# Rescheduling the per-chunk residual, layer-norm and projection work inside phase 1 of a two-layer GNN kernel

A Trainium2 kernel in raw Bass, reviewed for correctness before it was run.

## The reference

~~~python
import numpy as np
import jax
import jax.numpy as jnp
def _softmax(x, axis=-1):
    return jax.nn.softmax(x, axis=axis)
def _gelu(x):
    return jax.nn.gelu(x, approximate=True)
def _silu(x):
    return jax.nn.silu(x)
def _sigmoid(x):
    return jax.nn.sigmoid(x)
def _layernorm(x, axis=-1, eps=1e-05):
    m = jnp.mean(x, axis=axis, keepdims=True)
    v = jnp.var(x, axis=axis, keepdims=True)
    return (x - m) / jnp.sqrt(v + eps)
def _scatter_add(tgt, idx, src, axis=0):
    return tgt.at[idx].add(src)
def _segment_sum(src, seg, n):
    return jax.ops.segment_sum(src, seg, n)
kernel_name = 'mk_adj_preln_d2_adj_r2_4e5a16'
def setup_inputs(seed: int=0):
    np.random.seed(seed)
    _w = jnp.asarray
    def _rec_inputs():
        import jax
        import jax.numpy as jnp
        _gk = jax.random.key(seed)
        x = -0.000929 + 1 * jax.random.normal(jax.random.fold_in(_gk, 1), (8192, 128), jnp.float32)
        _w = (1.0 + jnp.arange(8192, dtype=jnp.float32)) ** (-0.5)
        _w = _w / _w.mean()
        _pij = jnp.clip(0.000488281 * _w[:, None] * _w[None, :], 0.0, 1.0)
        _a = jax.random.uniform(jax.random.fold_in(_gk, 2), (8192, 8192)) < _pij
        _a = jnp.logical_or(_a, jnp.eye(8192, dtype=bool))
        _af = _a.astype(jnp.float32)
        _af = _af * jax.random.uniform(jax.random.fold_in(_gk, 3), (8192, 8192), jnp.float32, 0.05, 1)
        adj = _af
        return (x, adj)
    x, adj = _rec_inputs()
    def _L0_gnn_setup():
        import jax, jax.numpy as jnp
        import numpy as np
        CUTOFF = 0.5
        key = jax.random.key(seed)
        k_z, k_d, k_w, k_mu, k_sg = jax.random.split(key, 5)
        N, D_IN, D_OUT = (4096, 128, 128)
        z = jax.random.normal(k_z, (N, D_IN), dtype=jnp.float32)
        dist_matrix = jax.random.uniform(k_d, (N, N), dtype=jnp.float32)
        W = jax.random.normal(k_w, (D_IN, D_OUT), dtype=jnp.float32)
        B = jnp.zeros((D_OUT,), dtype=jnp.float32)
        mu = jax.random.normal(k_mu, (1,), dtype=jnp.float32)
        sigma = jax.random.normal(k_sg, (1,), dtype=jnp.float32)
        return {'z': z, 'dist_matrix': dist_matrix, 'W': W, 'B': B, 'mu': mu, 'sigma': sigma}
    _L0_gnn_all = _L0_gnn_setup()
    _L0_gnn_in = {k: v for k, v in _L0_gnn_all.items() if k in ('W', 'B', 'mu', 'sigma')}
    del _L0_gnn_all
    def _L1_gnn_setup():
        import jax, jax.numpy as jnp
        import numpy as np
        N = 4096
        C_IN = 128
        C_OUT = 128
        key = jax.random.key(seed)
        k1, k2, k3, k4 = jax.random.split(key, 4)
        x = jax.random.normal(k1, (N, C_IN), dtype=jnp.float32)
        adj = jax.random.uniform(k2, (N, N), dtype=jnp.float32)
        mask = jax.random.uniform(k3, (N, N), dtype=jnp.float32)
        W = jax.random.normal(k4, (C_OUT, C_IN), dtype=jnp.float32) * (1.0 / np.sqrt(C_IN))
        return {'x': x, 'adj': adj, 'mask': mask, 'W': W}
    _L1_gnn_all = _L1_gnn_setup()
    _L1_gnn_in = {k: v for k, v in _L1_gnn_all.items() if k in ('W',)}
    del _L1_gnn_all
    return {'x': x, 'adj': adj, 'L0_gnn_W': _L0_gnn_in['W'], 'L0_gnn_B': _L0_gnn_in['B'], 'L0_gnn_mu': _L0_gnn_in['mu'], 'L0_gnn_sigma': _L0_gnn_in['sigma'], 'L1_gnn_W': _L1_gnn_in['W']}
def reference(x, adj, L0_gnn_W, L0_gnn_B, L0_gnn_mu, L0_gnn_sigma, L1_gnn_W):
    import jax
    import jax.numpy as jnp
    def _L0_gnn_ref(z, dist_matrix, W, B, mu, sigma):
        import jax, jax.numpy as jnp
        import numpy as np
        CUTOFF = 0.5
        N = dist_matrix.shape[0]
        h = z @ W + B
        mask = (dist_matrix < CUTOFF) & ~jnp.eye(N, dtype=bool)
        r = jnp.where(mask, dist_matrix, 1.0)
        sens = jnp.exp(-(1.0 / r - 1.0 / mu[0]) ** 2 / (2.0 * sigma[0] ** 2))
        S = jnp.where(mask, sens, 0.0)
        return S @ h
    def _L1_gnn_ref(x, adj, mask, W):
        import jax, jax.numpy as jnp
        import numpy as np
        N = 4096
        C_IN = 128
        C_OUT = 128
        n = adj.shape[0]
        adj_eff = adj * mask + jnp.eye(n, dtype=adj.dtype)
        h = jnp.einsum('nc,oc->no', x, W)
        return jnp.matmul(adj_eff, h)
    h = jnp.maximum(_layernorm(x, axis=-1), 0.0)
    x = x + _L0_gnn_ref(h, adj, L0_gnn_W, L0_gnn_B, L0_gnn_mu, L0_gnn_sigma)
    h = jnp.maximum(_layernorm(x, axis=-1), 0.0)
    x = x + _L1_gnn_ref(h, adj, adj, L1_gnn_W)
    return x
_drawn_inputs = setup_inputs
def setup_inputs(seed=0):
    import zlib
    import numpy as np
    out = dict(_drawn_inputs(seed))
    spreads = {'L0_gnn_B': (0.0, 0.8)}
    factors = {'L0_gnn_W': 7.581}
    for name, (base, spread) in spreads.items():
        noise = np.random.default_rng([zlib.crc32(name.encode()), seed]).standard_normal(out[name].shape)
        drawn = base * np.exp(spread * noise) if base else spread * noise
        out[name] = jnp.asarray(drawn.astype(out[name].dtype))
    for name, factor in factors.items():
        out[name] = (out[name] * factor).astype(out[name].dtype)
    return out
~~~

## The kernel before

This version passed the check below.

~~~python
from contextlib import ExitStack
import concourse.bass as bass
from concourse import mybir
ALU = mybir.AluOpType
ACT = mybir.ActivationFunctionType
F32 = mybir.dt.float32
F32R = mybir.dt.float32r
P = 128
D = 128
N = 8192
CHUNK = 512
NC = N // CHUNK
G = CHUNK // P
TILE = G * CHUNK
GROUP = 4
NG = NC // GROUP
A_RING = 4
S_RING = 8
Q_RING = 2
R_RING = 4
DIAG = CHUNK + P
LN_EPS = 1e-5
CUTOFF = 0.5
TINY = 2.0 ** -60
def order_of(s):
    with_l2, without = iter(range(GROUP * s)), iter(range(GROUP * s, NC))
    n = GROUP * s
    return [next(with_l2) if (i + 1) * n // NC > i * n // NC else next(without) for i in range(NC)]
ORDER = [order_of(s) for s in range(NG)]
WITH_EXTRAS = (1, 2)
EXTRA_AFTER = (2, 6, 10, 14)
def items_of(s):
    items = []
    for i, J in enumerate(ORDER[s]):
        items.append((J, i))
        if s in WITH_EXTRAS and i in EXTRA_AFTER:
            items.append((GROUP * (s - 1) + EXTRA_AFTER.index(i), None))
    return items
ITEMS = [items_of(s) for s in range(NG)]
LOADS = [len(items) for items in ITEMS]
LOAD_BASE = [GROUP * sum(LOADS[:s]) for s in range(NG + 1)]
PLACE = [[items.index((J, i)) for i, J in enumerate(ORDER[s])] for s, items in enumerate(ITEMS)]
OWN_RANK = [[sum(i is not None for _, i in items[:p]) for p in range(len(items) + 1)]
            for items in ITEMS]
L2_RANK = [[sum(i is None or J < GROUP * s for J, i in items[:p]) for p in range(len(items) + 1)]
           for s, items in enumerate(ITEMS)]
L2_N = [ranks[-1] for ranks in L2_RANK]
L2_BASE = [GROUP * sum(L2_N[:s]) for s in range(NG + 1)]
PH1 = NC * NC
PH2_FIRST = [GROUP * (s + 1) if s + 1 in WITH_EXTRAS else GROUP * s for s in range(NG)]
PH2_N = [NC - first for first in PH2_FIRST]
PH2_BASE = [GROUP * sum(PH2_N[:s]) for s in range(NG)]
def l2_before(s, c, p):
    return L2_BASE[s] + (c - GROUP * s) * L2_N[s] + L2_RANK[s][p]
def load_rounds(s, c, p):
    return LOAD_BASE[s] // A_RING + (c - GROUP * s) * (LOADS[s] // A_RING) + p // A_RING + 1
def group_before(s, c):
    return (c - 1) // GROUP if isinstance(c, int) else s
def loads_back(s, c, p, back):
    if p >= back:
        return s, c, p - back
    before = group_before(s, c)
    return before, c - 1, p - back + LOADS[before]
def ph2_before(s, c, k):
    return PH2_BASE[s] + (c - GROUP * s) * PH2_N[s] + k
def ph2_half(s, c, k):
    return PH2_BASE[s] // 2 + (c - GROUP * s) * (PH2_N[s] // 2) + k // 2
def ph2_loaded(s, c, k):
    return (16 * (LOAD_BASE[NG] // A_RING + 1 + k // A_RING)
            + (16 // A_RING) * (PH2_BASE[s] + (c - GROUP * s) * PH2_N[s]))
def phase1_chunks(eng, body):
    for s in range(NG):
        first = max(1, GROUP * s)
        body(s, first)
        with eng.Fori(first + 1, GROUP * (s + 1)) as c:
            body(s, c)
def phase2_pairs(eng, body, first_apart=False, last_apart=False):
    for s in range(NG):
        lo, hi = GROUP * s, GROUP * (s + 1)
        if s == 0 or first_apart or (s == NG - 1 and last_apart):
            for c in range(lo, hi, 2):
                body(s, c)
        else:
            with eng.Fori(lo // 2, hi // 2) as half:
                body(s, half * 2)
def gnn_program(nc, xT, adjT, W0, B0, mu, sigma, W1T, outT):
    with ExitStack() as ctx:
        def sb(name, shape):
            return ctx.enter_context(nc.sbuf_tensor(name, shape, F32))
        def bank(name):
            return ctx.enter_context(nc.psum_tensor(name, [P, CHUNK], F32))
        def sem(name):
            return ctx.enter_context(nc.semaphore(name))
        acc_dram = nc.dram_tensor("acc_dram", [D, N], F32).ap()
        h_size, s_size, q_size = NC * G * D, S_RING * TILE, Q_RING * TILE
        arena_size = 4 * (2 * h_size + s_size + q_size)
        ctx.enter_context(nc.sbuf_tensor("arena", [P, arena_size // 4], F32))
        arena = nc.sbuf_base - arena_size
        def at(name, shape, words, dtype=F32):
            return nc.alloc_sbuf_tensor_at(name, shape, dtype, offset=arena + 4 * words)
        h1 = at("h1", [P, NC * G, D], 0)
        h2 = at("h2", [P, NC * G, D], h_size)
        s_ring = at("s_ring", [P, s_size], 2 * h_size)
        q_ring = at("q_ring", [P, q_size], 2 * h_size + s_size)
        h2_high = at("h2_high", [P, NC * G, D], 0, F32R)
        h2_low = at("h2_low", [P, NC * G, D], h_size, F32R)
        high_ring = at("high_ring", [P, R_RING * TILE], 2 * h_size, F32R)
        low_ring = at("low_ring", [P, R_RING * TILE], 2 * h_size + R_RING * TILE, F32R)
        square_ring = at("square_ring", [P, R_RING * TILE], 2 * h_size + R_RING * TILE)
        a_ring = sb("a_ring", [P, A_RING * TILE + CHUNK])
        x_buf = [sb(f"x_buf{n}", [D, CHUNK]) for n in range(2)]
        centred_buf = [sb(f"centred_buf{n}", [D, CHUNK]) for n in range(3)]
        square_buf = [sb(f"square_buf{n}", [D, CHUNK]) for n in range(2)]
        rstd_buf = [sb(f"rstd_buf{n}", [D, CHUNK]) for n in range(2)]
        normed_buf = [sb(f"normed_buf{n}", [D, CHUNK]) for n in range(2)]
        acc_buf = square_buf[1]
        extra_buf = x_buf[1]
        acc_in = rstd_buf
        out_buf = normed_buf
        bias_rows = sb("bias_rows", [P, D])
        w0 = sb("w0", [D, D])
        w1 = sb("w1", [D, D])
        mean_of = sb("mean_of", [D, D])
        eye_strip = sb("eye_strip", [P, (2 * GROUP - 1) * P])
        small = sb("small", [P, 16])
        mu_c, sigma_c, inv_mu, neg_2c, var2, inv_var2, neg_k, c_sq, exp_bias, tiny_c, eps_c = (
            small[:, n:n + 1] for n in range(11))
        p_l1 = bank("p_l1")
        p_l2 = [bank("p_l2a"), bank("p_l2b")]
        p_stat = [bank("p_stat0"), bank("p_stat1"), bank("p_stat2"), p_l2[1]]
        p_proj = [bank("p_proj0"), bank("p_proj1")]
        a_loaded = [sem(f"a_loaded{n}") for n in range(A_RING)]
        x_loaded = [sem("x_loaded0"), sem("x_loaded1")]
        weights_loaded = sem("weights_loaded")
        params_loaded = sem("params_loaded")
        param_step = sem("param_step")
        strip_zeroed = sem("strip_zeroed")
        strip_ready = sem("strip_ready")
        diag_marked = sem("diag_marked")
        premasked = sem("premasked")
        ln_done = sem("ln_done")
        recip_done = sem("recip_done")
        squared = sem("squared")
        sens_done = sem("sens_done")
        s_used = sem("s_used")
        q_ready = sem("q_ready")
        q_used = sem("q_used")
        x1_added = sem("x1_added")
        acc_added = sem("acc_added")
        acc_complete = sem("acc_complete")
        acc_stored = sem("acc_stored")
        extra_loaded = sem("extra_loaded")
        extra_added = sem("extra_added")
        extra_stored = sem("extra_stored")
        mean_done = sem("mean_done")
        centred = sem("centred")
        dev_squared = sem("dev_squared")
        var_done = sem("var_done")
        log_var_done = sem("log_var_done")
        rstd_done = sem("rstd_done")
        normed = sem("normed")
        projected = sem("projected")
        h_ready = sem("h_ready")
        h_split = sem("h_split")
        h_high_done = sem("h_high_done")
        high_ready = sem("high_ready")
        pool_square = sem("pool_square")
        act_square = sem("act_square")
        low_ready = sem("low_ready")
        final_done = sem("final_done")
        acc_loaded = [sem("acc_loaded0"), sem("acc_loaded1")]
        out_stored = [sem("out_stored0"), sem("out_stored1")]
        def tile(ring, slot):
            return ring[:, slot * TILE:(slot + 1) * TILE]
        def a_tile(slot):
            return tile(a_ring, slot)
        def s_tile(slot):
            return tile(s_ring, slot)
        def diagonal(ring, slot):
            v = ring[:, slot * TILE:slot * TILE + G * DIAG]
            return v.rearrange("p (g n) -> p g n", g=G)[:, :, 0:P]
        def eye_if_diagonal(J, c, s):
            first = c * P + (GROUP - 1 - J) * P
            return eye_strip[:, bass.ds(first, P)].unsqueeze(1).to_broadcast([P, G, P])
        def adj_tile(c, J):
            return adjT[bass.ds(c * NC + J, 1), :, :].rearrange("t p n -> p (t n)")
        def columns(dram, c):
            return dram[:, bass.ds(c * CHUNK, CHUNK)]
        block = ctx.enter_context(nc.Block())
        @block.sync
        def _(sp):
            def free_slot(s, c, p):
                s, c, p = loads_back(s, c, p, A_RING)
                squares = l2_before(s, c, p + 1)
                if not isinstance(squares, int):
                    sp.compute_val(squares)
                sp.wait_ge(premasked, c * NC + OWN_RANK[s][p + 1])
                if not (isinstance(squares, int) and squares == 0):
                    sp.wait_ge(q_ready, squares)
            def load_tile(s, c, p):
                J, i = ITEMS[s][p]
                if not (isinstance(c, int) and c == 0 and p < A_RING):
                    free_slot(s, c, p)
                sp.dma_start(a_tile(p % A_RING), adj_tile(c if i is not None else c - GROUP, J)
                             ).then_inc(a_loaded[p % A_RING], 16)
            def load_x(n):
                if n >= 2:
                    sp.wait_ge(centred, n - 1)
                sp.dma_start(x_buf[n % 2][:, :], columns(xT, n)).then_inc(x_loaded[n % 2], 16)
            load_x(0)
            sp.dma_start(mu_c, mu.partition_broadcast(P)).then_inc(params_loaded, 16)
            sp.dma_start(sigma_c, sigma.partition_broadcast(P)).then_inc(params_loaded, 16)
            load_tile(0, 0, 0)
            sp.dma_start(w0[:, :], W0).then_inc(weights_loaded, 16)
            sp.dma_start(w1[:, :], W1T).then_inc(weights_loaded, 16)
            sp.dma_start(bias_rows[:, :], B0.partition_broadcast(P)).then_inc(weights_loaded, 16)
            load_x(1)
            for i in range(1, NC):
                load_tile(0, 0, i)
                if 2 <= i:
                    load_x(i)
            def store_acc(c):
                sp.wait_ge(acc_complete, c + 1)
                sp.dma_start(columns(acc_dram, c), acc_buf[:, :]).then_inc(acc_stored, 16)
            def chunk(s, c):
                for p in range(LOADS[s]):
                    load_tile(s, c, p)
                    i = ITEMS[s][p][1]
                    if i == 3 and not (isinstance(c, int) and c == 1):
                        store_acc(c - 2)
                    if i == 3:
                        sp.wait_ge(centred, c + NC - 1)
                        sp.dma_start(x_buf[0][:, :], columns(xT, c - 1)).then_inc(x_loaded[0], 16)
                    if i == 8 and group_before(s, c) in WITH_EXTRAS:
                        sp.wait_ge(extra_added, c - GROUP)
                        sp.dma_start(columns(acc_dram, c - 1 - GROUP), extra_buf[:, :]).then_inc(
                            extra_stored, 16)
                    if i == 12 and s in WITH_EXTRAS:
                        sp.wait_ge(acc_stored, 16 * (c - GROUP + 1))
                        if not (isinstance(c, int) and c == GROUP):
                            sp.wait_ge(extra_stored, 16 * (c - GROUP))
                        sp.dma_start(extra_buf[:, :], columns(acc_dram, c - GROUP)).then_inc(
                            extra_loaded, 16)
            phase1_chunks(sp, chunk)
            sp.wait_ge(centred, 2 * NC - 1)
            sp.dma_start(x_buf[0][:, :], columns(xT, NC - 1)).then_inc(x_loaded[0], 16)
            store_acc(NC - 2)
            def load_tile2(s, c, k):
                n = ph2_before(s, c, k)
                if isinstance(n, int) and n < A_RING:
                    free_slot(NG - 1, NC - 1, LOADS[NG - 1] + n)
                else:
                    if k % 2 == 0:
                        pool_squares = ph2_half(s, c, k) - A_RING // 2 + 1
                        if not isinstance(n, int):
                            sp.compute_val(pool_squares)
                    sp.wait_ge(high_ready, n - A_RING + 1)
                    if k % 2 == 0:
                        sp.wait_ge(pool_square, pool_squares)
                sp.dma_start(a_tile(k % A_RING), adj_tile(c, PH2_FIRST[s] + k)).then_inc(
                    a_loaded[k % A_RING], 16)
            def pair(s, c0):
                for c in (c0, c0 + 1):
                    for k in range(PH2_N[s]):
                        load_tile2(s, c, k)
                        if isinstance(c, int) and c == 1 and k == 0:
                            store_acc(NC - 1)
            phase2_pairs(sp, pair)
        @block.tensor
        def _(pe):
            def l1(s, c, i):
                J, t = ORDER[s][i], c * NC + i
                if isinstance(c, int) and c == 0:
                    pe.wait_ge(h_ready, J + 1)
                elif i == 0:
                    pe.wait_ge(x1_added, c)
                pe.wait_ge(sens_done, t + 1)
                for g in range(G):
                    last = pe.matmul(p_l1[:, :], h1[:, J * G + g, :],
                                     s_tile(i % S_RING)[:, g * CHUNK:(g + 1) * CHUNK],
                                     start=(i == 0 and g == 0), stop=(i == NC - 1 and g == G - 1))
                last.then_inc(s_used, 1)
            def l2(s, c, p):
                (J, i), r = ITEMS[s][p], L2_RANK[s][p]
                extra = i is None
                first = J == (GROUP * (s - 1) if extra else 0)
                if first and not extra:
                    pe.wait_ge(acc_added, c)
                if first and extra and not (isinstance(c, int) and c == GROUP):
                    pe.wait_ge(extra_added, c - GROUP)
                pe.wait_ge(h_ready, NC + J + 1)
                pe.wait_ge(q_ready, l2_before(s, c, p) + 1)
                for g in range(G):
                    last = pe.matmul(p_l2[1 if extra else 0][:, :], h2[:, J * G + g, :],
                                     tile(q_ring, r % Q_RING)[:, g * CHUNK:(g + 1) * CHUNK],
                                     start=(first and g == 0),
                                     stop=(J == GROUP * s - 1 and g == G - 1))
                last.then_inc(q_used, 1)
            def mean(n, b):
                if b is None:
                    pe.wait_ge(rstd_done, n)
                elif n >= 4:
                    pe.wait_ge(rstd_done, n - 3)
                if b is not None:
                    pe.wait_ge(x_loaded[b], 16 * (n // 2 + 1))
                sb_ = 0 if b is None else n % 4
                b = b or 0
                pe.matmul(p_stat[sb_][:, :], mean_of[:, :], x_buf[b][:, :], start=True,
                          stop=True).then_inc(mean_done, 1)
            def variance(n, b, stat):
                pe.wait_ge(dev_squared, n + 1)
                pe.matmul(p_stat[stat][:, :], mean_of[:, :], square_buf[b][:, :], start=True,
                          stop=True).then_inc(var_done, 1)
            def project(n, b, w, apart):
                pe.wait_ge(normed, n + 1)
                if not apart:
                    if not (isinstance(n, int) and n == NC):
                        pe.wait_ge(acc_complete, n - NC)
                    pe.matmul(p_proj[1][:, :], w[:, :], normed_buf[b][:, :], start=True, stop=True)
                if not (isinstance(n, int) and n < 2):
                    pe.wait_ge(h_ready, n - 1 if apart else n)
                for g in range(G):
                    last = pe.matmul(p_proj[b][:, g * P:(g + 1) * P],
                                     normed_buf[b][:, g * P:(g + 1) * P], w[:, :],
                                     start=True, stop=True)
                last.then_inc(projected, 1)
            pe.wait_ge(param_step, 2)
            mean(0, 0)
            for m in range(NC + 3):
                if m + 1 < NC:
                    mean(m + 1, (m + 1) % 2)
                if m >= 5:
                    l1(0, 0, m - 5)
                if m < NC:
                    variance(m, m % 2, m % 4)
                if m == 3:
                    pe.wait_ge(weights_loaded, 48)
                if m >= 3:
                    project(m - 3, (m - 3) % 2, w0, True)
            for i in (NC - 2, NC - 1):
                l1(0, 0, i)
            def chunk(s, c):
                for p, (J, i) in enumerate(ITEMS[s]):
                    if i is not None:
                        l1(s, c, i)
                    if i == 0:
                        mean(c + NC - 1, None)
                    if i is None or J < GROUP * s:
                        l2(s, c, p)
                    if i == 5:
                        variance(c + NC - 1, 0, 0)
                    if i == 8:
                        project(c + NC - 1, 0, w1, False)
            phase1_chunks(pe, chunk)
            def l2_rest(s, c, par, k):
                J, n = PH2_FIRST[s] + k, ph2_before(s, c, k)
                if isinstance(c, int) and c == 0:
                    pe.wait_ge(h_split, k + 1)
                pe.wait_ge(low_ready, n + 1)
                for g in range(G):
                    columns_of_g = slice(k % R_RING * TILE + g * CHUNK,
                                         k % R_RING * TILE + (g + 1) * CHUNK)
                    high, low = high_ring[:, columns_of_g], low_ring[:, columns_of_g]
                    parts = ((h2_high, high), (h2_high, low), (h2_low, high))
                    for m, (h, q) in enumerate(parts):
                        last = pe.matmul(p_l2[1 - par][:, :], h[:, J * G + g, :], q,
                                         start=(k == 0 and g == 0 and m == 0),
                                         stop=(k == PH2_N[s] - 1 and g == G - 1
                                               and m == len(parts) - 1))
                last.then_inc(s_used, 1)
            def pair(s, c0):
                for par in range(2):
                    c = c0 + par
                    if isinstance(c, int) and c == 1:
                        pe.wait_ge(acc_added, NC)
                    if not (isinstance(c, int) and c < 2):
                        pe.wait_ge(final_done, c - 1)
                    for k in range(PH2_N[s]):
                        if isinstance(c, int) and c == 0 and k == 0:
                            pe.wait_ge(x1_added, NC)
                            mean(2 * NC - 1, None)
                        l2_rest(s, c, par, k)
                        if isinstance(c, int) and c == 0:
                            if k == 1:
                                variance(2 * NC - 1, 0, 0)
                            if k == 8:
                                project(2 * NC - 1, 0, w1, False)
            phase2_pairs(pe, pair)
        @block.vector
        def _(dve):
            steps = [0]
            def small_step(instruction):
                steps[0] += 1
                instruction.then_inc(param_step, 1)
                dve.wait_ge(param_step, steps[0])
            dve.memset(eye_strip[:, :], 0.0).then_inc(strip_zeroed, 1)
            small_step(dve.memset(tiny_c, TINY))
            small_step(dve.memset(mean_of[:, :], 1.0 / D))
            small_step(dve.memset(eps_c, LN_EPS))
            dve.wait_ge(params_loaded, 32)
            small_step(dve.reciprocal(inv_mu, mu_c))
            small_step(dve.tensor_scalar(neg_2c, inv_mu, -2.0, None, ALU.mult))
            small_step(dve.tensor_tensor(var2, sigma_c, sigma_c, ALU.mult))
            small_step(dve.tensor_scalar(var2, var2, 2.0, None, ALU.mult))
            small_step(dve.reciprocal(inv_var2, var2))
            small_step(dve.tensor_scalar(neg_k, inv_var2, -1.0, None, ALU.mult))
            small_step(dve.tensor_tensor(c_sq, inv_mu, inv_mu, ALU.mult))
            small_step(dve.tensor_tensor(exp_bias, c_sq, neg_k, ALU.mult))
            dve.wait_ge(strip_ready, 1)
            def premask(s, c, i):
                J, t = ORDER[s][i], c * NC + i
                slot = PLACE[s][i] % A_RING
                dve.wait_ge(a_loaded[slot], 16 * load_rounds(s, c, PLACE[s][i]))
                if GROUP * s <= J < GROUP * (s + 1):
                    d = diagonal(a_ring, slot)
                    dve.tensor_tensor(d, d, eye_if_diagonal(J, c, s), ALU.add).then_inc(diag_marked, 1)
                    dve.wait_ge(diag_marked, c * GROUP + J - GROUP * s + 1)
                if not (isinstance(c, int) and t < S_RING):
                    dve.wait_ge(s_used, t - S_RING + 1)
                dve.scalar_tensor_tensor(out=s_tile(i % S_RING), in0=a_tile(slot), scalar=CUTOFF,
                                         in1=a_tile(slot), op0=ALU.is_lt,
                                         op1=ALU.mult).then_inc(premasked, 1)
            def square(t, slot):
                dve.wait_ge(recip_done, t + 1)
                v = s_tile(slot)
                dve.scalar_tensor_tensor(out=v, in0=v, scalar=neg_2c, in1=v, op0=ALU.add,
                                         op1=ALU.mult).then_inc(squared, 1)
            def centre(n, b, cb, stat):
                if isinstance(n, int) and 3 <= n < NC:
                    dve.wait_ge(normed, n - 2)
                dve.wait_ge(mean_done, n + 1)
                dve.tensor_tensor(centred_buf[cb][:, :], x_buf[b][:, :], p_stat[stat][:, :],
                                  ALU.subtract).then_inc(centred, 1)
            def norm_relu(n, b, cb, apart):
                dve.wait_ge(rstd_done, n + 1)
                if not (isinstance(n, int) and n < 2):
                    dve.wait_ge(projected, n - 1 if apart else n)
                dve.scalar_tensor_tensor(out=normed_buf[b][:, :], in0=centred_buf[cb][:, :], scalar=0.0,
                                         in1=rstd_buf[b][:, :], op0=ALU.max,
                                         op1=ALU.mult).then_inc(normed, 1)
            def keep_h1(n):
                dve.wait_ge(projected, n + 1)
                if n == 0:
                    dve.wait_ge(weights_loaded, 48)
                dve.tensor_tensor(h1[:, n * G:(n + 1) * G, :],
                                  p_proj[n % 2][:, :].rearrange("p (g n) -> p g n", g=G),
                                  bias_rows[:, :].unsqueeze(1).to_broadcast([P, G, D]),
                                  ALU.add).then_inc(h_ready, 1)
            def complete_acc(c):
                dve.wait_ge(projected, c + NC + 1)
                dve.wait_ge(acc_added, c + 1)
                dve.tensor_tensor(acc_buf[:, :], p_proj[1][:, :], acc_buf[:, :],
                                  ALU.add).then_inc(acc_complete, 1)
            def keep_h2(c):
                dve.wait_ge(projected, c + NC + 1)
                dve.tensor_copy(h2[:, bass.ds(c * G, G), :],
                                p_proj[0][:, :].rearrange("p (g n) -> p g n", g=G)).then_inc(h_ready, 1)
            def add_x1(c):
                dve.wait_ge(s_used, (c + 1) * NC)
                dve.wait_ge(x_loaded[0], 16 * (c + NC // 2 + 1))
                dve.tensor_tensor(x_buf[0][:, :], p_l1[:, :], x_buf[0][:, :],
                                  ALU.add).then_inc(x1_added, 1)
            def add_extra(l2_tiles, c):
                dve.wait_ge(q_used, l2_tiles)
                dve.wait_ge(extra_loaded, 16 * (c + 1))
                dve.tensor_tensor(extra_buf[:, :], p_l2[1][:, :], extra_buf[:, :],
                                  ALU.add).then_inc(extra_added, 1)
            def add_acc(s, c, l2_tiles):
                dve.wait_ge(x1_added, c + 1)
                if not (isinstance(c, int) and c == 0):
                    dve.wait_ge(acc_stored, 16 * c)
                if s == 0:
                    dve.tensor_copy(acc_buf[:, :], x_buf[0][:, :]).then_inc(acc_added, 1)
                else:
                    dve.wait_ge(q_used, l2_tiles)
                    dve.tensor_tensor(acc_buf[:, :], p_l2[0][:, :], x_buf[0][:, :],
                                      ALU.add).then_inc(acc_added, 1)
            for i in range(NC):
                premask(0, 0, i)
                centre(i, i % 2, i % 3, i % 4)
                if i >= 2:
                    square(i - 2, (i - 2) % S_RING)
                    norm_relu(i - 2, i % 2, (i - 2) % 3, True)
                if i >= 4:
                    keep_h1(i - 4)
            for n in (NC - 2, NC - 1):
                norm_relu(n, n % 2, n % 3, True)
                keep_h1(n - 2)
            keep_h1(NC - 2)
            keep_h1(NC - 1)
            def chunk(s, c):
                before = group_before(s, c)
                for i in range(NC):
                    premask(s, c, i)
                    if i == 5:
                        if before in WITH_EXTRAS:
                            add_extra(l2_before(s, c, 0), c - 1 - GROUP)
                        add_x1(c - 1)
                    square(c * NC + i - 2, (i - 2) % S_RING)
                    if i == 6:
                        add_acc(before, c - 1, l2_before(s, c, 0))
                    if i == 7:
                        centre(c + NC - 1, 0, 0, 0)
                    if i == 11:
                        norm_relu(c + NC - 1, 0, 0, False)
                    if i == 13:
                        keep_h2(c - 1)
                    if i == 14:
                        complete_acc(c - 1)
            phase1_chunks(dve, chunk)
            square(PH1 - 2, (NC - 2) % S_RING)
            square(PH1 - 1, (NC - 1) % S_RING)
            def split_h2(J):
                at_step = ORDER[NG - 1].index(J)
                dve.wait_ge(s_used, PH1 - NC + at_step + 1)
                if J < GROUP * (NG - 1):
                    dve.wait_ge(q_used, l2_before(NG - 1, NC - 1, PLACE[NG - 1][at_step] + 1))
                if J == NC - 1:
                    dve.wait_ge(h_ready, 2 * NC)
                rows = slice(J * G, (J + 1) * G)
                dve.tensor_copy(h2_high[:, rows, :], h2[:, rows, :]).then_inc(h_high_done, 1)
                dve.wait_ge(h_high_done, J - PH2_FIRST[0] + 1)
                dve.tensor_tensor(h2_low[:, rows, :], h2[:, rows, :],
                                  h2_high[:, rows, :].bitcast(F32), ALU.subtract).then_inc(h_split, 1)
            def low(s, c, k):
                dve.wait_ge(high_ready, ph2_before(s, c, k) + 1)
                if k % 2 == 0:
                    dve.wait_ge(pool_square, ph2_half(s, c, k) + 1)
                slot = k % R_RING
                dve.tensor_tensor(tile(low_ring, slot), tile(square_ring, slot),
                                  tile(high_ring, slot).bitcast(F32), ALU.subtract).then_inc(low_ready, 1)
            def finish(s, c, par, stored):
                dve.wait_ge(s_used, PH1 + ph2_before(s, c, PH2_N[s]))
                dve.wait_ge(acc_loaded[par], stored + 16)
                if not (isinstance(stored, int) and stored == 0):
                    dve.wait_ge(out_stored[par], stored)
                dve.tensor_tensor(out_buf[par][:, :], p_l2[1 - par][:, :], acc_in[par][:, :],
                                  ALU.add).then_inc(final_done, 1)
            def pair(s, c0):
                for par in range(2):
                    c = c0 + par
                    for k in range(PH2_N[s]):
                        low(s, c, k)
                        if k == 2 and not (isinstance(c, int) and c == 0):
                            finish(group_before(s, c), c - 1, 1 - par, 8 * (c0 - 2) + 16 * par)
                        if isinstance(c, int) and c == 0:
                            last_job(k)
            def last_job(k):
                if k == 0:
                    centre(2 * NC - 1, 0, 0, 0)
                    split_h2(6)
                if k == 1:
                    add_acc(NG - 1, NC - 1, L2_BASE[NG])
                if 1 <= k <= 4:
                    split_h2(2 * k + 5)
                    split_h2(2 * k + 6)
                if k == 6:
                    norm_relu(2 * NC - 1, 0, 0, False)
                if k == 8:
                    keep_h2(NC - 1)
                    split_h2(NC - 1)
                    complete_acc(NC - 1)
            for J in (4, 5):
                split_h2(J)
            add_x1(NC - 1)
            phase2_pairs(dve, pair, first_apart=True)
            finish(NG - 1, NC - 1, 1, 16 * (NC // 2 - 1))
        @block.scalar
        def _(act):
            act.preload_act_table_set("natural_log_exp_and_others")
            act.wait_ge(param_step, 3)
            def log(c, i):
                act.wait_ge(premasked, c * NC + i + 1)
                v = s_tile(i % S_RING)
                act.activation(v, v, ACT.Ln, bias=tiny_c).then_inc(ln_done, 1)
            def reciprocal(t, slot):
                act.wait_ge(ln_done, t + 1)
                v = s_tile(slot)
                act.activation(v, v, ACT.Exp, scale=-1.0).then_inc(recip_done, 1)
            def sensitivity(t, slot):
                act.wait_ge(squared, t + 1)
                v = s_tile(slot)
                act.activation(v, v, ACT.Exp, bias=exp_bias, scale=neg_k).then_inc(sens_done, 1)
            def rstd(n, b, stat, apart):
                act.wait_ge(var_done, n + 1)
                if not (isinstance(n, int) and n < 2):
                    act.wait_ge(normed, n - 1 if apart else n)
                act.activation(rstd_buf[b][:, :], p_stat[stat][:, :], ACT.Ln,
                               bias=eps_c).then_inc(log_var_done, 1)
                act.wait_ge(log_var_done, n + 1)
                act.activation(rstd_buf[b][:, :], rstd_buf[b][:, :], ACT.Exp,
                               scale=-0.5).then_inc(rstd_done, 1)
            for i in range(NC):
                log(0, i)
                if i >= 1:
                    reciprocal(i - 1, (i - 1) % S_RING)
                    rstd(i - 1, (i - 1) % 2, (i - 1) % 4, True)
                if i == 2:
                    act.wait_ge(param_step, 11)
                if i >= 2:
                    sensitivity(i - 2, (i - 2) % S_RING)
            rstd(NC - 1, 1, 3, True)
            def chunk(s, c):
                for i in range(NC):
                    log(c, i)
                    reciprocal(c * NC + i - 1, (i - 1) % S_RING)
                    sensitivity(c * NC + i - 2, (i - 2) % S_RING)
                    if i == 10:
                        rstd(c + NC - 1, 0, 0, False)
            phase1_chunks(act, chunk)
            reciprocal(PH1 - 1, (NC - 1) % S_RING)
            sensitivity(PH1 - 2, (NC - 2) % S_RING)
            sensitivity(PH1 - 1, (NC - 1) % S_RING)
            def load_acc(c, par, finished):
                act.wait_ge(acc_stored, 16 * (c + 1))
                if isinstance(c, int) and c == 0:
                    act.wait_ge(extra_stored, 16 * GROUP * len(WITH_EXTRAS))
                if finished is not None:
                    act.wait_ge(final_done, finished)
                act.dma_start(acc_in[par][:, :], columns(acc_dram, c)).then_inc(acc_loaded[par], 16)
            def store_out(c, par):
                act.wait_ge(final_done, c + 1)
                act.dma_start(columns(outT, c), out_buf[par][:, :]).then_inc(out_stored[par], 16)
            def high(s, c, k):
                n = ph2_before(s, c, k)
                slot = k % R_RING
                a = a_tile(k % A_RING)
                act.wait_ge(a_loaded[k % A_RING], ph2_loaded(s, c, k))
                act.wait_ge(s_used, PH1 + n - R_RING + 1)
                if k % 2:
                    act.activation(tile(square_ring, slot), a, ACT.Square).then_inc(act_square, 1)
                act.activation(tile(high_ring, slot), a, ACT.Square).then_inc(high_ready, 1)
            def pair(s, c0):
                for par in range(2):
                    c = c0 + par
                    for k in range(PH2_N[s]):
                        high(s, c, k)
                        if k == 3 and not (isinstance(c, int) and c == 0):
                            store_out(c - 1, 1 - par)
                            if not (isinstance(c, int) and (c == NC - 1 or c == 1)):
                                load_acc(c + 1, 1 - par, c)
                        if isinstance(c, int) and c == 0:
                            if k == 5:
                                rstd(2 * NC - 1, 0, 0, False)
                            if k == PH2_N[0] - 1:
                                act.wait_ge(normed, 2 * NC)
                                load_acc(0, 0, None)
                                load_acc(1, 1, None)
                        if isinstance(c, int) and c == 1 and k == 5:
                            load_acc(2, 0, 1)
            phase2_pairs(act, pair, last_apart=True)
            store_out(NC - 1, 1)
            for par in range(2):
                act.wait_ge(out_stored[par], 16 * (NC // 2))
        @block.gpsimd
        def _(pool):
            pool.wait_ge(strip_zeroed, 1)
            eye = eye_strip[:, (GROUP - 1) * P:GROUP * P]
            pool.affine_select(out=eye, in_=eye, compare_op=ALU.not_equal, fill=1.0, base=0,
                               pattern=[[-1, P]], channel_multiplier=1).then_inc(strip_ready, 1)
            def square_deviation(n, b, cb, apart):
                pool.wait_ge(centred, n + 1)
                if not (isinstance(n, int) and n < 2):
                    pool.wait_ge(var_done, n - 1 if apart else n)
                pool.tensor_tensor(square_buf[b][:, :], centred_buf[cb][:, :], centred_buf[cb][:, :],
                                   ALU.mult).then_inc(dev_squared, 1)
            for n in range(NC):
                square_deviation(n, n % 2, n % 3, True)
            def square_adj(s, c, p):
                n, r = l2_before(s, c, p), L2_RANK[s][p]
                pool.wait_ge(a_loaded[p % A_RING], 16 * load_rounds(s, c, p))
                if not (isinstance(n, int) and n < Q_RING):
                    pool.wait_ge(q_used, n - Q_RING + 1)
                a = a_tile(p % A_RING)
                pool.tensor_tensor(tile(q_ring, r % Q_RING), a, a, ALU.mult).then_inc(q_ready, 1)
            def chunk(s, c):
                for p, (J, i) in enumerate(ITEMS[s]):
                    if i == 8:
                        square_deviation(c + NC - 1, 0, 0, False)
                    if i is None or J < GROUP * s:
                        square_adj(s, c, p)
            phase1_chunks(pool, chunk)
            def pair(s, c0):
                for par in range(2):
                    c = c0 + par
                    for k in range(0, PH2_N[s], 2):
                        n = ph2_before(s, c, k)
                        pool.wait_ge(a_loaded[k % A_RING], ph2_loaded(s, c, k))
                        pool.wait_ge(s_used, PH1 + n - R_RING + 1)
                        a = a_tile(k % A_RING)
                        pool.tensor_tensor(tile(square_ring, k % R_RING), a, a,
                                           ALU.mult).then_inc(pool_square, 1)
                        if isinstance(c, int) and c == 0 and k == 0:
                            square_deviation(2 * NC - 1, 0, 0, False)
            phase2_pairs(pool, pair)
def kernel(x, adj, L0_gnn_W, L0_gnn_B, L0_gnn_mu, L0_gnn_sigma, L1_gnn_W):
    import numpy as np
    import concourse.bacc as bacc
    from concourse.bass_utils import run_bass_kernel_spmd
    tiles = np.asarray(adj).reshape(NC, CHUNK, NC, G, P).transpose(0, 2, 4, 3, 1)
    arrays = {
        "xT": np.ascontiguousarray(np.asarray(x).T),
        "adjT": np.ascontiguousarray(tiles).reshape(NC * NC, P, TILE),
        "W0": np.ascontiguousarray(L0_gnn_W),
        "B0": np.ascontiguousarray(L0_gnn_B),
        "mu": np.ascontiguousarray(L0_gnn_mu),
        "sigma": np.ascontiguousarray(L0_gnn_sigma),
        "W1T": np.ascontiguousarray(np.asarray(L1_gnn_W).T),
    }
    nc = bacc.Bacc("TRN2", target_bir_lowering=False, num_devices=1)
    args = [nc.dram_tensor(name, a.shape, mybir.dt.from_np(a.dtype), kind="ExternalInput").ap()
            for name, a in arrays.items()]
    outT = nc.dram_tensor("outT", (D, N), F32, kind="ExternalOutput").ap()
    gnn_program(nc, *args, outT)
    r = run_bass_kernel_spmd(nc, [arrays], core_ids=[0])
    return np.ascontiguousarray(r.results[0]["outT"].T)
~~~

## The change

In phase 1, each chunk's sixteen steps carry the tail work of the chunk before: add the residual, collect the layer-2 partial sum, normalise, project and store. The change moves most of that tail one step later on the Vector, Scalar, GpSimd and Tensor engines. The in-order engines then reach each piece when its inputs are more likely to be ready, and the main premask, square and matmul stream stalls less. The arithmetic, buffers and semaphore totals stay as they were.

~~~diff
--- before.py
+++ after.py
@@ -348,9 +348,9 @@
                     if i is None or J < GROUP * s:
                         l2(s, c, p)
                     if i == 5:
                         variance(c + NC - 1, 0, 0)
-                    if i == 8:
+                    if i == 9:
                         project(c + NC - 1, 0, w1, False)
             phase1_chunks(pe, chunk)
             def l2_rest(s, c, par, k):
                 J, n = PH2_FIRST[s] + k, ph2_before(s, c, k)
@@ -491,22 +491,22 @@
             def chunk(s, c):
                 before = group_before(s, c)
                 for i in range(NC):
                     premask(s, c, i)
-                    if i == 5:
+                    if i == 6:
                         if before in WITH_EXTRAS:
                             add_extra(l2_before(s, c, 0), c - 1 - GROUP)
                         add_x1(c - 1)
                     square(c * NC + i - 2, (i - 2) % S_RING)
-                    if i == 6:
+                    if i == 7:
                         add_acc(before, c - 1, l2_before(s, c, 0))
-                    if i == 7:
+                    if i == 8:
                         centre(c + NC - 1, 0, 0, 0)
-                    if i == 11:
+                    if i == 12:
                         norm_relu(c + NC - 1, 0, 0, False)
-                    if i == 13:
+                    if i == 14:
                         keep_h2(c - 1)
-                    if i == 14:
+                    if i == 15:
                         complete_acc(c - 1)
             phase1_chunks(dve, chunk)
             square(PH1 - 2, (NC - 2) % S_RING)
             square(PH1 - 1, (NC - 1) % S_RING)
@@ -604,9 +604,9 @@
                 for i in range(NC):
                     log(c, i)
                     reciprocal(c * NC + i - 1, (i - 1) % S_RING)
                     sensitivity(c * NC + i - 2, (i - 2) % S_RING)
-                    if i == 10:
+                    if i == 11:
                         rstd(c + NC - 1, 0, 0, False)
             phase1_chunks(act, chunk)
             reciprocal(PH1 - 1, (NC - 1) % S_RING)
             sensitivity(PH1 - 2, (NC - 2) % S_RING)
@@ -674,9 +674,9 @@
                 a = a_tile(p % A_RING)
                 pool.tensor_tensor(tile(q_ring, r % Q_RING), a, a, ALU.mult).then_inc(q_ready, 1)
             def chunk(s, c):
                 for p, (J, i) in enumerate(ITEMS[s]):
-                    if i == 8:
+                    if i == 9:
                         square_deviation(c + NC - 1, 0, 0, False)
                     if i is None or J < GROUP * s:
                         square_adj(s, c, p)
             phase1_chunks(pool, chunk)
~~~

## The check

The check is the build for the chip, then a run in the instruction-level simulator with its race detector on. The run must end, and the outputs must be finite and agree with the reference within bounds. The ways it can end:

A. it passes
B. a data race: two accesses to the same memory (SBUF, PSUM or DRAM) that nothing orders, a PSUM bank conflict among them
C. a semaphore race: a wait that different increments can meet, or an increment or clear that is not ordered with a wait and can change what the wait sees
D. deadlock or hang: instructions wait on each other for ever, whether the build finds the cycle, the simulator stops, or the run times out
E. NaN or inf turns up in an output or on the way
F. wrong values: finite, but they differ from the reference by more than the check allows
G. a read of memory that was never written or still holds another tile's data, or an access out of bounds
H. the build refuses the kernel: no space, an operand or instruction that the hardware rules do not allow, or a check of the builder such as low-precision accumulation
I. the chip stops the program with an error

## The review, before the run

All semaphores are placed by hand. Moving a producer later within an in-order engine adds everything in front of it to what its consumers wait for. The rings bound how far that can go: `A_RING` = 4, `S_RING` = 8, `Q_RING` = 2.

**Safe: counts.** No call is added or removed. Increments of `x1_added`, `acc_added`, `centred`, `normed`, `projected` and `h_ready` per chunk are unchanged, so every threshold still has its matching total.

**Safe: buffer hazards.**
- `x_buf[0]` is reloaded after `sp.wait_ge(centred, c + NC - 1)`. `add_acc` still precedes `centre` on Vector, and `centre` waits for `mean_done`.
- `acc_buf` is guarded by `acc_stored` and `acc_complete`.
- `p_l1` is guarded by `x1_added`, `p_proj` by `h_ready` and `acc_complete`, and `p_stat[0]` by `rstd_done`.

**Safe: S ring.** `centre` now follows `premask(8)`, which needs `s_used` of `c*NC+1`. That is `l1(0)`, released by `add_x1` at step 6. `norm_relu` follows `premask(12)`, which needs `c*NC+5`. The Tensor engine at its `variance` has reached `c*NC+6`.

**Safe: variance against GpSimd.** The Tensor engine blocks at step 5 until GpSimd's `square_deviation`, now at step 9. In between, GpSimd may square at most two layer-2 tiles. For s=1 and s=2 these are the extra after 6 and i=7. For s=3 they are i=6 and 7. Step 8 carries no layer-2 tile in any group, so the count stays at two.

**Doubtful: `add_acc` at step 7 against the first layer-2 matmul.** `l2` holds `if first and not extra: pe.wait_ge(acc_added, c)`. The tile with J=0 is i=3 for s=1, but i=1 for s=2 and s=3.

Take s=2, c=8. The items are p0:i0, p1:i1*, p2:i2, p3:extra*, p4:i3*, p5:i4, p6:i5*, p7:i6, p8:extra*, p9:i7*, where * marks layer-2 tiles. `L2_BASE[2]` is 32.

1. The Tensor engine finishes `l1(1)` and stops at p1 for `acc_added` ≥ 8. `q_used` stays at 32.
2. Vector issues the eighth `add_acc` at i=7, after `premask(7)`. That premask needs p9 in the A ring.
3. SP must first load p8. `free_slot` looks four back, at p4, and waits for `q_ready` ≥ `l2_before(2, 8, 5)` = 35. The load of p9 looks back to p5 and also needs 35.
4. GpSimd squares p1 and p3, reaching 34. For p4, n = 34 and `pool.wait_ge(q_used, n - Q_RING + 1)` needs 33.
5. `q_used` = 33 comes only from the Tensor engine's matmul at p1, which is step 1.

This is a closed cycle over Tensor, Vector, SP and GpSimd, independent of timing. In the old version `add_acc` sat at i=6, behind p7. Loading p7 looks back to p3 and needs only `q_ready` ≥ 34, which two Q slots allow. The old schedule was therefore at its limit.

s=3 has the same fault. i=7 is p7, its load looks back to p3, and three squares (i=1, 2, 3) are needed with only two slots.

s=1 escapes. i=7 is p9, which looks back to p5 and needs two squares.

**Earlier failures.** In s=0 no layer-2 tile exists. In s=1 the extra's wait on `extra_added` is met at Vector step 6, behind p7, which needs only one square. `keep_h2(3)` at step 14 still comes before the p18 and p19 consumers. Chunks 1 to 7 run through with unchanged ordering, so no race or wrong value appears before c=8.

**Shapes and numerics.** Operands, slices, dtypes and instructions are untouched.

**Least trusted place:** `if i == 7: add_acc(before, c - 1, l2_before(s, c, 0))` on Vector.

A 2%, B 2%, C 1%, D 93%, E 0.5%, F 0.5%, G 0.5%, H 0.3%, I 0.2%.

Forecast: D.

## The result

The version deadlocked.

~~~text
DeadlockException: Deadlock detected!
simulate(): machine quiescent with 18 timeline(s) still parked — deadlock:
  core 0 I-2782: parked on SemWait { wait: SyncWait { sync_type: semaphore, id: 121, ant_name: Some("acc_added"), wait_mode: sem_ge_imm, wait_value: Some(8), wait_reg: None }, receive_overhead_ns: 12 }
  core 0 I-5844: parked on SemWait { wait: SyncWait { sync_type: semaphore, id: 101, ant_name: Some("a_loaded1"), wait_mode: sem_ge_imm, wait_value: Some(624), wait_reg: None }, receive_overhead_ns: 11 }
  core 0 I-666: parked on SemWait { wait: SyncWait { sync_type: semaphore, id: 118, ant_name: Some("q_ready"), wait_mode: sem_ge_imm, wait_value: Some(35), wait_reg: None }, receive_overhead_ns: 0 }
  core 0 I-7667: parked on SemWait { wait: SyncWait { sync_type: semaphore, id: 112, ant_name: Some("premasked"), wait_mode: sem_ge_imm, wait_value: Some(136), wait_reg: None }, receive_overhead_ns: 8 }
  core 0 I-7669: parked on DeviceAcquire { device: Engine { engine: Activation, component: WAIT_STAGE }, role: OTHER, parts: DeviceParts { mask: 65535, mode: 0 } }
  core 0 I-7671: parked on DeviceAcquire { device: Engine { engine: Activation, component: WAIT_STAGE }, role: OTHER, parts: DeviceParts { mask: 65535, mode: 0 } }
  core 0 I-7673: parked on DeviceAcquire { device: Engine { engine: Activation, component: WAIT_STAGE }, role: OTHER, parts: DeviceParts { mask: 65535, mode: 0 } }
  core 0 I-7675: parked on DeviceAcquire { device: Engine { engine: Activation, component: WAIT_STAGE }, role: OTHER, parts: DeviceParts { mask: 65535, mode: 0 } }
  core 0 I-7677: parked on DeviceAcquire { device: Engine { engine: Activation, component: WAIT_STAGE }, role: OTHER, parts: DeviceParts { mask: 65535, mode: 0 } }
  core 0 I-7679: parked on DeviceAcquire { device: Engine { engine: Activation, component: WAIT_STAGE }, role: OTHER, parts: DeviceParts { mask: 65535, mode: 0 } }
  core 0 I-7681: parked on DeviceAcquire { device: Engine { engine: Activation, component: WAIT_STAGE }, role: OTHER, parts: DeviceParts { mask: 65535, mode: 0 } }
  core 0 I-7683: parked on DeviceAcquire { device: Engine { engine: Activation, component: WAIT_STAGE }, role: OTHER, parts: DeviceParts { mask: 65535, mode: 0 } }
  core 0 I-7691: parked on DeviceAcquire { device: Engine { engine: Activation, component: ISSUE_QUEUE }, role: OTHER, parts: DeviceParts { mask: 65535, mode: 0 } }
  core 0 I-8897: parked on SemWait { wait: SyncWait { sync_type: semaphore, id: 119, ant_name: Some("q_used"),
~~~

## The repair

A later version passed the same check. Against the failing version:

~~~diff
--- before.py
+++ after.py
@@ -347,9 +347,9 @@
                         mean(c + NC - 1, None)
                     if i is None or J < GROUP * s:
                         l2(s, c, p)
-                    if i == 5:
+                    if i == 3:
                         variance(c + NC - 1, 0, 0)
-                    if i == 9:
+                    if i == 6:
                         project(c + NC - 1, 0, w1, False)
             phase1_chunks(pe, chunk)
             def l2_rest(s, c, par, k):
@@ -492,20 +492,20 @@
                 before = group_before(s, c)
                 for i in range(NC):
                     premask(s, c, i)
-                    if i == 6:
+                    if i == 2:
                         if before in WITH_EXTRAS:
                             add_extra(l2_before(s, c, 0), c - 1 - GROUP)
                         add_x1(c - 1)
                     square(c * NC + i - 2, (i - 2) % S_RING)
-                    if i == 7:
+                    if i == 3:
                         add_acc(before, c - 1, l2_before(s, c, 0))
+                    if i == 4:
+                        centre(c + NC - 1, 0, 0, 0)
                     if i == 8:
-                        centre(c + NC - 1, 0, 0, 0)
-                    if i == 12:
                         norm_relu(c + NC - 1, 0, 0, False)
-                    if i == 14:
+                    if i == 10:
                         keep_h2(c - 1)
-                    if i == 15:
+                    if i == 11:
                         complete_acc(c - 1)
             phase1_chunks(dve, chunk)
             square(PH1 - 2, (NC - 2) % S_RING)
@@ -605,7 +605,7 @@
                     log(c, i)
                     reciprocal(c * NC + i - 1, (i - 1) % S_RING)
                     sensitivity(c * NC + i - 2, (i - 2) % S_RING)
-                    if i == 11:
+                    if i == 7:
                         rstd(c + NC - 1, 0, 0, False)
             phase1_chunks(act, chunk)
             reciprocal(PH1 - 1, (NC - 1) % S_RING)
@@ -675,7 +675,7 @@
                 pool.tensor_tensor(tile(q_ring, r % Q_RING), a, a, ALU.mult).then_inc(q_ready, 1)
             def chunk(s, c):
                 for p, (J, i) in enumerate(ITEMS[s]):
-                    if i == 9:
+                    if i == 5:
                         square_deviation(c + NC - 1, 0, 0, False)
                     if i is None or J < GROUP * s:
                         square_adj(s, c, p)
~~~

## Which parts matter

Each of these was run through the same check:

- only the part of the repair at lines 350 to 352 (from `if i == 5:`) of the failing version: deadlocked, as before
- only the part of the repair at lines 495 to 495 (from `if i == 6:`) of the failing version: deadlocked, as before
- only the part of the repair at lines 500 to 508 (from `if i == 7:`) of the failing version: deadlocked, as before
- only the part of the repair at lines 608 to 608 (from `if i == 11:`) of the failing version: deadlocked, as before
- only the part of the repair at lines 678 to 678 (from `if i == 9:`) of the failing version: deadlocked, as before
- the repair without its part at lines 350 to 352 (from `if i == 5:`) of the failing version: deadlocked, as before

## Why

The fault is that `add_acc` moved from step 6 to step 7 of the Vector engine's chunk loop. It therefore stands behind `premask(s, c, 7)`, and at chunk 8 that premask needs an adjacency tile that cannot be loaded until `add_acc` has run.

Group s=2 starts at c=8. Its items are p0:i0, p1:i1*, p2:i2, p3:extra*, p4:i3*, p5:i4, p6:i5*, p7:i6, p8:extra*, p9:i7*, where * marks a tile that GpSimd squares. `L2_BASE[2]` is 32. In code order:

1. Tensor stops in `l2` at p1, which has J=0, on `pe.wait_ge(acc_added, c)`. The message shows `acc_added` ≥ 8. The matmuls behind that wait would bring `q_used` to 33.
2. The eighth increment is `add_acc` for chunk 7, called at i=7 of chunk 8, after `premask`. Vector is parked before it on `a_loaded1` ≥ 624. That is round 39 of slot 1: 36 + 9 // 4 + 1 = 39, so p9.
3. SP issues p8 before p9. Its `free_slot` for p8 looks back to p4 and waits for `q_ready` ≥ 32 + 3 = 35, as printed.
4. GpSimd squares p1 and p3. For p4, n is 34 and `pool.wait_ge(q_used, n - Q_RING + 1)` asks for 33. The message is cut off before that value, but names `q_used`.

33 comes only from step 1, so the ring is closed. Scalar waits for `premasked` ≥ 136, which is `log(8, 7)`, behind the unfinished premask. It is a bystander.

In the passing version `add_acc` stood behind `premask` of i=6, which is p7. Loading p7 looks back to p3 and needs `q_ready` 34, which two Q slots allow.

The repair cures the cycle by moving `add_x1` to step 2 and `add_acc` to step 3. Step 3 is p4, whose load looks back to p0 and needs no square of this chunk. Both lines count:

- Line 495 alone leaves `add_acc` at step 7, so the cycle stays.
- Lines 500 to 508 alone put `add_acc` at step 3 ahead of `add_x1` at step 6. `dve.wait_ge(x1_added, c + 1)` then waits for a later instruction of the same engine, by count already in chunk 1.

The Tensor, Scalar and GpSimd parts do not touch the original cycle, and each alone deadlocked. They keep those engines in step with the earlier Vector tail. The run without lines 350 to 352 shows that this part is needed. With `project` at Tensor step 9, `l1(9)` needs the square of tile 9, at Vector step 11. Vector stands earlier, at `keep_h2` in step 10, waiting for `projected`. That run tested the `variance` and `project` lines together. By count `project` is enough to block.

The runs of parts print no parked instructions, so their stopping places rest on code. No run leaves out the Scalar or the GpSimd part. Putting back only `if i == 6:` before `add_acc` would remove this cycle by count (not run).

## On a chip

Yes, the program would hang on a chip: every link of the cycle is a semaphore wait or an engine's program order, and no timing breaks it. This rests on the code and on the Trainium skill's "Debugging Trainium Hangs", which lists an unsatisfiable set of semaphore waits among the usual causes; no run on a chip is shown.

## The review in hindsight

The review was right, in the letter and in the place. The deciding step was to write out the items of s=2 and ask what `premask(7)` needs: "SP must first load p8. `free_slot` looks four back, at p4, and waits for `q_ready` ≥ `l2_before(2, 8, 5)` = 35."

The message shows the same chunk and the same values: `acc_added` 8, `q_ready` 35, and an `a_loaded1` threshold that decodes to p9. The comparison with the old step 6, where p7 needs only 34, explained why the earlier version passed.

Its claim that s=3 has the same fault follows from the code, but no run shows it, since chunk 8 stops first. The 33 it gave for `q_used` also rests on counting, because the message is cut off there. No real flaw is found.

## What to carry to other kernels

When work moves to a later step of an in-order engine, list everything now in front of it, and follow those waits through the load ring and each smaller ring behind it. Here one step raised the need from two squared tiles to three, with two slots, and only in the groups s=2 and s=3, where the consumer of the moved result comes at step 1.
Count every group with its own item order; seven chunks of this loop ran through before the stop.
When a tail is moved earlier, check whether its partners on the other engines must move too: the repair without its Tensor part still deadlocked.
